# A change to a kernel

A Trainium2 kernel in raw Bass. Each change is traced through the code before it is run; then its result is given, and at the end why.

## The inputs

The reference program's inputs, by name, type and shape:

~~~text
x: float32 [6250, 256]
src: int32 [200000]
dst: int32 [200000]
L0_gnn_W: float32 [256, 256]
L0_gnn_b: float32 [256]
L0_mix_Wqkv: float32 [768, 256]
L0_mix_ln1_g: float32 [256]
L0_mix_ln1_b: float32 [256]
L0_mix_W1: float32 [256, 256]
L0_mix_b1: float32 [256]
L0_mix_W2: float32 [256, 256]
L0_mix_b2: float32 [256]
L0_mix_ln2_g: float32 [256]
L0_mix_ln2_b: float32 [256]
L0_ffn_gate_w: float32 [256, 8]
L0_ffn_gate_b: float32 [8]
L0_ffn_w1: float32 [8, 256, 1024]
L0_ffn_b1: float32 [8, 1024]
L0_ffn_w2: float32 [8, 1024, 256]
L0_ffn_b2: float32 [8, 256]
~~~

## The kernel

This version passes the check below. Parts that the changes do not touch are left out, as marked.

~~~python
from contextlib import ExitStack
import numpy as np
import concourse.bass as bass
from concourse import mybir
from concourse.alu_op_type import AluOpType as ALU
F32 = mybir.dt.float32
F16 = mybir.dt.float16
BF16 = mybir.dt.bfloat16
I32 = mybir.dt.int32
I16 = mybir.dt.int16
ACTF = mybir.ActivationFunctionType
AX = mybir.AxisListType
N = 6250
D = 256
E = 200000
NT = 49
LAST = N - 48 * 128
EP, EC = 125, 1600
NR = 12493
PT = 25
# ... lines 21 to 24 left out
PAIR = 2
N_GATHER = 22
PSUB = (10, 10, 10, 10, 10, 10, 4)
NX, NF, CAP = 8, 1024, 977
RW = 272
ST = 8
SLAST = CAP - 7 * 128
PARTS = ((0, 1, 2, 3), (4,), (5, 6, 7))
# ... lines 33 to 38 stand in the diff
GROUPS = [list(range(4 * g, 4 * g + 4)) for g in range(11)] + [[44, 45, 46], [47, 48]]
ORDER_M = 'gfmohcdb'
VNORM = 2000
EARLY = 8
GCOST = 1.8
ORD = 0
SLACK_W = 1000
MID = 4
IF_TAIL = 1000
EPS = 1e-5
HUGE = 10 ** 6
C_ID, C_TRI, C_BD, C_E977, C_DESC, C_TOK, C_IOTA, C_2G, C_SEL, C_TILE = 0, 128, 256, 388, 396, 404, 453, 581, 606, 608
C_END = 633
class Lines:
    def __init__(self):
        self.times, self.T, self.dma, self.only = {}, None, 0, None
class Line:
    def __init__(self, lines, eng, sem):
        self.lines, self.eng, self.sem, self.n, self.seen, self.t = lines, eng, sem, 0, {}, 0
    def wait(self, w):
# ... lines 59 to 65 left out
        self.t = max(self.t, at(self.lines, w))
        if self.seen.get(sem.num, 0) < v and self.lines.only in (None, self):
            self.eng.wait_ge(sem, v)
            self.seen[sem.num] = v
    def do(self, waits, fn, ns=80):
        self.wait(waits)
        self.n += 1
        self.t += ns
        if self.lines.only in (None, self):
            fn(self.eng).then_inc(self.sem, 1)
        self.lines.times[self.sem.num, self.n] = self.t + 120
        return (self.sem, self.n)
    def raw(self, waits, fn):
        self.wait(waits)
        if self.lines.only in (None, self):
            fn(self.eng)
    def dma(self, waits, fn, lane, ns=60, busy=300):
        self.wait(waits)
        lane.n += 16
        self.t += ns
        if self.lines.only in (None, self):
            fn(self.eng).then_inc(lane.sem, 16)
        if busy is not None:
            self.lines.dma = max(self.t + 1300, self.lines.dma) + busy
        self.lines.times[lane.sem.num, lane.n] = self.lines.dma + 900 if busy is not None else self.t + 3500
        return (lane.sem, lane.n)
# ... lines 92 to 113 left out
def latest(*waits):
    last, rest = {}, list(waits)
# ... lines 116 to 122 left out
def at(lines, w):
    if not w:
        return 0
    if isinstance(w, int):
        return w
    if isinstance(w, list):
        return max(at(lines, v) for v in w)
    return lines.times.get((w[0].num, w[1]), 0)
# ... lines 131 to 133 left out
def run(lines, streams, background=()):
    while any(st.steps for st in streams):
# ... lines 136 to 156 left out
def bcast(ap, shape):
    return ap.to_broadcast(shape)
def build(nc, x, src, dst, gW, gb, wqkvT, ln1g, ln1b, cols, w1T, w2T, b2, ln2g, ln2b,
          gw, gateb, ew1, eb1, ew2, eb2, cst, sel, out):
    es = ExitStack()
    with es:
        def sb(name, shape, dt=F32):
# ... lines 164 to 170 left out
        cd = nc.dram_tensor("cd", (E,), I32).ap()
        buf = nc.dram_tensor("moebuf", (NX * CAP, RW), F32).ap()
        lines = Lines()
        V, A, T, G, S = (Line(lines, e, sem(n)) for e, n in (
            (nc.vector, "vec"), (nc.scalar, "act"), (nc.tensor, "pe"), (nc.gpsimd, "pool"), (nc.sync, "sp")))
        lines.T = T
        CS = sb("cs", [128, C_END])
        idf = CS[:, C_ID:C_ID + 128]
        twog = CS[:, C_2G:C_2G + PT]
# ... lines 180 to 183 left out
        ones32 = sb("ones32", [128, 128])
        onesb = sb("onesb", [65, 128], BF16)
        iotaE = sb("iotaE", [128, 128, 12], F16)
        R1 = sb("r1", [128, 12544])
        R2 = sb("r2", [128, 12544])
        R3 = sb("r3", [128, 12544])
# ... lines 190 to 192 left out
        wq16 = sb("wq16", [128, 2, 2, 768], F16)
        dI = R1[:, 0:EC + 1].bitcast(I32)
        sI = R1[0:EP, 1712:1712 + EC].bitcast(I32)
        cmI = R1[0:EP, 3424:3424 + EC].bitcast(I32)
        cm16 = cmI.bitcast(I16).rearrange("p (c h) -> p c h", h=2)
        unI = R1[:, 11610:11610 + EC // 2].bitcast(F16)
        cmp5 = R1[:, 5136:7636].rearrange("p (t c) -> p t c", t=PT)
        A16 = R1[:, 7800:9400].bitcast(F16).rearrange("p (t c) -> p t c", t=PT)
        T16, T16n, D16 = (R1[:, c:c + 101].bitcast(F16).rearrange("p (h c) -> p h c", h=2) for c in (9400, 9502, 9604))
        scrI = R1[:, 9706:9906].bitcast(I32)
        s1t = R1[0:EP, 9906:9906 + PT]
        hh = R1[:, 9932:9933]
        iota16 = R1[:, 9940:10004].bitcast(F16)
        dif = R1[:, 10010:10010 + EC].bitcast(I32)
        Gt = R1[:, :].bitcast(F16).rearrange("p (j c) -> p j c", j=NT)
        X = R2[:, :].rearrange("p (j c) -> p j c", j=NT)
# ... lines 209 to 218 left out
        U = g4(R2[:, take(1024):o])
# ... lines 220 to 230 left out
        wgf = k2(R3[:, 642:1154])
        wg16 = R3[:, 1154:1666].bitcast(F16).rearrange("p (h k f) -> p h k f", h=2, k=2)
        wqf = k2(R3[:, 1666:3202])
# ... lines 234 to 264 left out
        W = R4[:, 0:128 * PT].bitcast(I32).rearrange("p (t c) -> p t c", t=PT)
# ... lines 266 to 279 left out
        w2 = sb("w2", [128, 2, D])
        gws = sb("gws", [128, 2, NX])
        BD = sb("BD", [128, 2, 132])
        g1r = sb("g1r", [128, D])
        g2r = sb("g2r", [128, D])
        b2r = sb("b2r", [128, D])
        gbr = sb("gbr", [128, D])
# ... lines 287 to 289 left out
        mv = sb("mv", [128, NT, 2])
        st6 = sb("st6", [128, 8, 6])
        tbl = sb("tbl", [128, 10, NT])
        tb = {k: tbl[:, i, :] for i, k in enumerate(("ve", "r", "deg", "dinv", "gs", "dsc", "epv", "t0", "nm", "t1"))}
        nti = sb("nti", [128, NT], I32)
        nti2 = sb("nti2", [128, NT], I32)
        ptb = sb("ptb", [128, 8, PT])
        idx2 = sb("idx2", [128, PT], I32)
        sm = sb("sm", [128, 32])
        srow = sb("srow", [1, 112])
        smi = sb("smi", [1, 50], I32)
        flg = sb("flg", [1, 1], I32)
        cnt = sb("cnt", [1, 8], I32)
        flb = sb("flb", [128, 1])
        scl = sb("scl", [128, 6])
# ... lines 305 to 307 left out
        nb = sb("nb", [128, 3, 4])
        nt4 = sb("nt4", [128, 3, 4])
        nti4 = sb("nti4", [128, 3, 4], I32)
        zd = [sb(f"zd{i}", [128, 8]) for i in range(2)]
        gt = sb("gt", [128, 4, 4, 8])
        gt4 = sb("gt4", [128, 6, 4])
        oh16 = sb("oh16", [128, 4, 8], F16)
# ... lines 315 to 328 stand in the diff
            t = V.do([waits, V.do([waits], lambda e: e.memset(b[:, 0:n], 0.0))], lambda e: e.tensor_copy(h[:, 0:n], f[:, 0:n]), 200)
            for p in (0, 32, 64):
                yield [t]
                t = V.do([t], lambda e: e.tensor_copy(b[p:p + m, 0:n], h[p:p + m, 0:n]), 140)
                if p < 64:
                    yield [t]
                    t = V.do([t], lambda e: e.tensor_tensor(f[:, 0:n], f[:, 0:n], h[:, 0:n], ALU.subtract), 336)
# ... lines 336 to 338 left out
        def nv(n):
            return 70 + int(1.04 * n)
        def nh(n):
            return 70 + int(0.52 * n)
        def na(n, ap=0):
            return 60 + int(0.84 * n) + 93 * ap
        def n4(n):
            return max(110, int(1.68 * n))
        def n1(n):
            return max(27, int(0.42 * n))
        l_c, l_s, l_w, l_wq, l_wg = (lane(n) for n in ("l_c", "l_s", "l_w", "l_wq", "l_wg"))
        l_z = [lane(f"l_z{i}") for i in range(3)]
        l_e, l_e2, l_cd = lane("l_e"), lane("l_e2"), lane("l_cd")
        l_x = [lane(f"l_x{i}") for i in range(7)]
# ... lines 353 to 364 stand in the diff
                t_xl.append(S.dma([], lambda e: e.dma_start(
                    X[:, 8 * i:8 * i + 8, :], x[1024 * i:1024 * (i + 1), :].rearrange("(j p) c -> p j c", p=128)), l_x[i],
                    busy=2900))
# ... lines 368 to 373 stand in the diff
               V.do([], lambda e: e.tensor_copy(tri16[:, :], CS[:, C_TRI:C_TRI + 128])),
               V.do([], lambda e: e.memset(ones16[:, :], 1.0)),
               V.do([], lambda e: e.memset(ones32[:, :], 1.0)),
               V.do([], lambda e: e.memset(onesb[:, :], 1.0)),
               V.do([], lambda e: e.memset(sm[:, :], 0.0)),
               V.do([], lambda e: e.memset(ohs[:, :], 0.0))]
# ... lines 380 to 393 stand in the diff
            load_x0(i)
        t_sel = A.dma([], lambda e: e.dma_start(SEL, sel), l_s, busy=700)
        for dstt, srct in ((w1, w1T), (w2, w2T), (gws, gw)):
            A.dma([], lambda e: e.dma_start(dstt[:, :, :], wk(srct)), l_w)
        A.dma([], lambda e: e.dma_start(colp[:, :, :], cols), l_w)
        for t_, v in ((g1r, ln1g), (g2r, ln2g), (b2r, ln2b), (gbr, gb)):
            A.dma([], lambda e: e.dma_start(t_[:, :], v.partition_broadcast(128)), l_w)
# ... lines 401 to 404 left out
        t_w = A.dma([], lambda e: e.dma_start(eb1s[:, :, :], eb1), l_w, busy=3500)
        tI1, tI2 = scrI[0:EP, 0:100], scrI[0:EP, 100:200]
        d16 = dI[0:EP, 0:EC].rearrange("p (a b) -> p a b", b=16)[:, :, 0]
        V.do([t_d], lambda e: e.tensor_scalar(tI1, d16, 63, None, ALU.bitwise_and))
        t1 = V.do([], lambda e: e.tensor_scalar(tI2, d16, 8128, None, ALU.bitwise_and))
        t3 = V.do([], lambda e: e.tensor_copy(hh[0:EP, :], dI[0:EP, 0:1]))
        V.do([t1], lambda e: e.tensor_copy(T16[0:EP, 1, 0:100], tI1))
        V.do([], lambda e: e.tensor_copy(T16[0:EP, 0, 0:100], tI2))
        t1 = V.do([t3], lambda e: e.tensor_scalar(hh[0:EP, :], hh[0:EP, :], 0.5, None, ALU.mult))
        t1 = V.do([t1], lambda e: e.memset(hh[0:1, :], -1.0))
        V.do([], lambda e: e.memset(T16[0:EP, 0, 100:101], 0.0))
        t2 = V.do([], lambda e: e.tensor_copy(T16[0:EP, 1, 100:101], CS[0:EP, C_TOK:C_TOK + 1]))
        t1 = V.do([t1], lambda e: e.tensor_scalar(s1t, CS[0:EP, C_TILE:C_TILE + PT], -1.0, hh[0:EP, 0:1], ALU.mult, ALU.add))
        t2 = V.do([t2], lambda e: e.tensor_scalar(T16n[0:EP, :, :], T16[0:EP, :, :], -1.0, None, ALU.mult))
        for h in range(2):
            T.do([t2, t_c], lambda e: e.matmul(P[0][0:EP, 101 * h:101 * h + 101], id16[0:EP, 0:EP], T16[0:EP, h, :], start=True, stop=False))
# ... lines 421 to 478 stand in the diff
                for k in range(2):
                    tb1 = T.do([t_w, fp[3]], lambda e: e.matmul(
                        P[3][:, 200 + 4 * fc:201 + 4 * fc], w1[:, k, 128 * fc:128 * fc + 128], colp[:, k, 1:2],
                        start=k == 0, stop=k == 1))
            for fc in range(2):
                fp[3] = V.do([tb1], lambda e: e.tensor_tensor(
                    colp[:, fc, 3:4], P[3][:, 200 + 4 * fc:201 + 4 * fc], colp[:, fc, 2:3], ALU.add))
# ... lines 486 to 489 left out
        dgc = sb("dgc", [128, 4, PT])
        junk = [sb(f"junk{i}", [128, 128], F16) for i in range(4)]
        last_junk = [None] * 4
        ntwog = ptb[:, 0, :]
        t_ng = V.do([t_csl], lambda e: e.tensor_scalar(ntwog, twog, -1.0, -0.5, ALU.mult, ALU.add))
        def counts_stream():
            for t_ in range(PT):
                yield lambda: [ind[t_ // 5]] if t_ // 5 in ind else None
                yield room()
                t = last_junk[t_ % 2] = V.do([ind[t_ // 5], last_junk[t_ % 2]], lambda e: e.tensor_scalar(
                    junk[t_ % 2][:, :], W16[:, t_, :, 1], twog[:, t_:t_ + 1], 0.0, ALU.is_lt, ALU.add, accum_out=dgc[:, 0, t_:t_ + 1]), 265)
                jk = 2 + t_ % 2
                ta = last_junk[jk] = A.do([ind[t_ // 5], last_junk[jk], t_ng], lambda e: e.activation(
                    junk[jk][:, :], W16[:, t_, :, 1], ACTF.Sign, bias=ntwog[:, t_:t_ + 1], accum_out=dgc[:, 1, t_:t_ + 1]), 293)
            flow["cn"] = [t, ta]
            t_cn = V.do([ta], lambda e: e.tensor_scalar(dgc[:, 1, :], dgc[:, 1, :], -0.5, 64.0, ALU.mult, ALU.add))
# ... lines 506 to 512 stand in the diff
                t_uns = T.do([t_un, fp[0]], lambda e: e.matmul(
                    P[0][0:100, 256:257], unI[0:EP, c:c + 100], ones16[0:EP, 0:1], start=c == 0, stop=c + 100 == EC))
            for h in range(2):
                n = PT - h
                o_ = P[0][:, 32 * h:32 * h + n]
                T.do([t, t_sel, fp[0]], lambda e: e.matmul(o_, SEL[:, 128 * h:128 * h + 128], dgc[:, 2, 0:n], start=True, stop=False), 60)
                T.do([t], lambda e: e.matmul(o_, SEL[:, 256 + 128 * h:384 + 128 * h], dgc[:, 3, 0:n], start=False, stop=False), 60)
                T.do([t], lambda e: e.matmul(o_, SEL[:, 258 + 128 * h:386 + 128 * h], ptb[:, 6, 0:n], start=False, stop=h == 0), 60)
                if h:
                    T.do([t], lambda e: e.matmul(o_, SEL[:, 514:642], ptb[:, 6, 1:PT], start=False, stop=True), 60)
            for h in range(2):
                t = T.do([ts_], lambda e: e.matmul(P[0][0:1, 64 + 32 * h:64 + 32 * h + PT], CS[:, C_SEL + h:C_SEL + h + 1],
                                                 ptb[:, 6, :], start=True, stop=True))
            yield [t_cn]
            t_ = V.do([t_cn], lambda e: e.tensor_tensor(ptb[:, 5, :], W16[:, :, 127, 1], twog, ALU.subtract))
            t_ = V.do([t_], lambda e: e.tensor_scalar(ptb[:, 5, :], ptb[:, 5, :], 1.0, None, ALU.is_le))
            t_ = V.do([], lambda e: e.tensor_scalar(ptb[:, 4, :], ptb[:, 2, :], float(NR - 1), None, ALU.is_lt))
            t_ = V.do([t_], lambda e: e.tensor_tensor(ptb[:, 7, :], ptb[:, 5, :], ptb[:, 4, :], ALU.mult))
            t_ = V.do([t_], lambda e: e.tensor_reduce(sm[:, 4:5], ptb[:, 7, :], AX.X, ALU.add))
            yield [t, t_]
            V.do([t], lambda e: e.tensor_copy(sm[0:100, 3:4], P[0][0:100, 256:257]))
            t_ = V.do([(V.sem, V.n)], lambda e: e.tensor_tensor(sm[:, 5:6], sm[:, 4:5], sm[:, 3:4], ALU.add))
            t = T.do([t_], lambda e: e.matmul(P[0][0:1, 128:129], sm[:, 5:6], ones32[:, 0:1], start=True, stop=True))
            yield [t]
            V.do([t], lambda e: e.tensor_scalar(deg[:, 0:NT:2], P[0][:, 0:PT], 1.0, None, ALU.add))
            t_deg = V.do([], lambda e: e.tensor_scalar(deg[:, 1:NT:2], P[0][:, 32:32 + PT - 1], 1.0, None, ALU.add))
            V.do([], lambda e: e.tensor_copy(srow[:, 0:NT:2], P[0][0:1, 64:64 + PT]))
            V.do([], lambda e: e.tensor_copy(srow[:, 1:NT:2], P[0][0:1, 96:96 + PT - 1]))
# ... lines 541 to 547 stand in the diff
            t = V.do([t], lambda e: e.tensor_scalar(srow[:, 107:108], srow[:, 106:107], float(CAP_E), None, ALU.is_gt))
            t = V.do([t], lambda e: e.tensor_tensor(srow[:, 108:109], srow[:, 107:108], srow[:, 110:111], ALU.add))
            t_f = V.do([t], lambda e: e.tensor_scalar(srow[:, 109:110], srow[:, 108:109], 0.0, 20000.0, ALU.is_gt, ALU.mult))
            flow["fl"] = V.do([t_f], lambda e: e.tensor_copy(flg[:, :], srow[:, 109:110]))
            flow["sb"] = V.do([], lambda e: e.tensor_scalar(smi[0:1, 0:NT], srow[:, 0:NT], float(E - CAP_E), None, ALU.min))
# ... lines 553 to 573 stand in the diff
            j = len(x_next)
            return [flow["ln", j // 8], fr] if j < NT and ("ln", j // 8) in flow else None
        def g_gate():
            j = len(g_next)
            return [t_xt[j], flow["gs"]] if j < NT and j in t_xt and "fb" in flow and "wg" in flow else None
        def tile_stream(i):
            bk = (0, 2, 3, 7)[i]
            xb = xnb[i]
            fr = None
            if i == 0:
                yield lambda: [] if "fb" in flow else None
            while len(g_next) < NT:
                yield lambda: [fp[bk], g_gate()] if g_gate() else [fp[bk], x_gate(fr)] if x_gate(fr) else (
                    [] if len(g_next) == NT else None)
                if g_gate():
                    j = len(g_next)
                    g_next.append(j)
                    for k in range(2):
                        for a, b in PASSES:
                            t = T.do([t_xt[j], fp[bk], flow["wg"]], lambda e: e.matmul(
                                P[bk][:, 0:256], xnT[:, j, a, k, :], wg16[:, b, k, :],
                                start=k == 0 and a == 0 and b == 0, stop=k == 1 and a == 1), 107)
                    yield [t]
                    th = A.do([t, flow["gs"], flow["cn"], t_cd], lambda e: e.activation(
                        Gt[:, j, 0:D], P[bk][:, 0:256], ACTF.Copy, scale=tb["gs"][:, j:j + 1]), na(256, 1))
                    yield [th]
                    g_done[j] = fp[bk] = V.do([th], lambda e: e.scalar_tensor_tensor(
                        Gt[:, j, D:2 * D], P[bk][:, 0:256], tb["gs"][:, j:j + 1], Gt[:, j, 0:D], ALU.mult, ALU.subtract), nv(320))
                elif x_gate(fr):
                    j = len(x_next)
                    x_next.append(j)
                    if j < 12:
                        tx = A.do([flow["ln", j // 8], fr], lambda e: e.activation(
                            xb, X[:, j, :], ACTF.Identity, bias=tb["nm"][:, j:j + 1], scale=tb["r"][:, j:j + 1]), na(256, 2))
                    else:
                        tx = G.do([flow["ln", j // 8], fr], lambda e: e.tensor_scalar(
                            xb, X[:, j, :], tb["r"][:, j:j + 1], tb["nm"][:, j:j + 1], ALU.mult, ALU.add), 540)
                    yield [tx, fp[bk]]
                    for k in range(2):
                        fr = T.do([tx, fp[bk]], lambda e: e.transpose(
                            P[bk][:, 128 * k:128 * k + 128], xb[:, 128 * k:128 * k + 128], idf), 109)
                    yield [fr]
                    th = A.do([fr], lambda e: e.activation(
                        xnT[:, j, 0, :, :], k2(P[bk][:, 0:256]), ACTF.Copy, scale=1024.0), na(256))
                    yield [th]
                    t_xt[j] = fp[bk] = V.do([th], lambda e: e.scalar_tensor_tensor(
                        xnT[:, j, 1, :, :], k2(P[bk][:, 0:256]), 1024.0, xnT[:, j, 0, :, :], ALU.mult, ALU.subtract), nv(256))
        def gd_stream():
            for i in range(7):
                js = range(7 * i, 7 * i + 7)
                yield lambda: [g_done[j] for j in js] if all(j in g_done for j in js) else None
                t_gd.append(S.dma([g_done[j] for j in js], lambda e: e.dma_start(
                    gd[896 * i:896 * (i + 1), :].rearrange("(j p) c -> p j c", p=128), Gt[:, 7 * i:7 * i + 7, :]), l_g[i], busy=2550))
            flow["G"] = t_gd[-1]
# ... lines 628 to 639 left out
        def decode_stream():
# ... lines 641 to 646 left out
            for q in range(13):
                ts = range(2 * q, min(2 * q + 2, PT))
                n = len(ts)
                sl = slice(ts[0], ts[-1] + 1)
# ... lines 651 to 660 left out
                tk = V.do([tq, ti], lambda e: e.scalar_tensor_tensor(f2(tK16), f2(tI), 2.0, f2(tQ), ALU.mult, ALU.add), nv(256))
# ... lines 662 to 681 left out
        def kv_stream(i):
# ... lines 683 to 688 left out
            t1 = V.do([], lambda e: e.memset(v1[i][:, :, 128:129], 1.0))
# ... lines 690 to 721 left out
        def q_stream(i):
# ... lines 723 to 729 left out
            while len(q_next) < 26:
# ... lines 731 to 734 left out
                if not (all(j in t_xt for j in tiles) and "wq" in flow and at(lines, fr_q) <= lines.T.t):
# ... lines 736 to 740 left out
                for k in range(2):
                    for a, b in PASSES:
                        tq = T.do([fr_q, flow["wq"], [t_xt[j] for j in tiles]], lambda e: e.matmul(
                            P[bk][:, 0:n].rearrange("p (j n) -> p j n", j=nt), wq16[:, b, k, 128 * fc:128 * fc + 128],
# ... lines 745 to 750 left out
                yield room(A)
                A.do([tq, fr_qe, flow["qi"]], lambda e: e.activation(qE[i][:, 0:n], P[bk][:, 0:n], ACTF.Exp, scale=qi), na(n, 1))
                fr_q = A.do([], lambda e: e.activation(qR[i][:, 0:n], P[bk][:, 0:n], ACTF.Relu, scale=qi), na(n, 1))
                yield [fr_q, fr_qo]
                yield room()
                fr_qe = V.do([fr_q, fr_qo], lambda e: e.scalar_tensor_tensor(
                    qo[i][:, 0:n], qE[i][:, 0:n], 1.0, qR[i][:, 0:n], ALU.min, ALU.add), nv(n))
                fr_qo = S.dma([fr_qe], lambda e: e.dma_start(qd[fc, :, 512 * g:512 * g + n], qo[i][:, 0:n]), l_q, busy=730)
# ... lines 759 to 761 left out
            fp[bk] = fr_q
        def kv_end():
            yield lambda: [fr_kp] if not left["kv"] and not left["q"] and "G" in flow else None
            qi = scl[:, 2:3]
            done = (T.sem, T.n)
            for k in range(2):
                V.do([fr_kp], lambda e: e.tensor_scalar(BD[:, k, 0:128], P[1][:, 129 * k:129 * k + 128], qi, None, ALU.mult))
                tk = V.do([], lambda e: e.tensor_copy(sm[:, 20 + k:21 + k], P[1][:, 129 * k + 128:129 * k + 129]))
            for k in range(2):
                ta = V.do([tk], lambda e: e.tensor_tensor(BD[:, k, 0:128], BD[:, k, 0:128], CS[:, C_BD:C_BD + 128], ALU.mult))
                t = V.do([ta], lambda e: e.tensor_scalar(
                    BD[:, k, 128:132], CS[:, C_BD + 128:C_BD + 132], sm[:, 20 + k:21 + k], None, ALU.mult))
            t_rec = V.do([done], lambda e: e.memset(rec[:, :, :], 0.0))
            flow["kv"] = [t, done, (A.sem, A.n), t_rec]
# ... lines 776 to 782 stand in the diff
        fbank = (0, 2, 4, 5, 6, 7)
        def flat(arr, i):
            return arr[bass.ds(i * EP, EP)].rearrange("(p c) -> p c", c=1)
        def fb_sp(e):
            r = e.value_load(flg[0:1, 0:1])
            with e.If(r > 0):
                start(e)
                with e.Fori(0, EC) as i:
                    e.wait_ge(fb["gosp"], 1)
                    e.sem_clear(fb["gosp"])
                    e.dma_start(fI[1][0:EP, :], flat(dst, i)).then_inc(fb["ds"], 16)
# ... lines 794 to 798 left out
                for q in range(PASS_N):
                    with e.Fori(0, EC) as i:
# ... lines 801 to 803 left out
                        e.dma_start(fI[1][0:EP, :], flat(dst, i)).then_inc(fb["ds"], 16)
            e.end_ifs()
        def fb_pool(e):
            r = e.value_load(flg[0:1, 0:1])
            with e.If(r > 0):
                start(e)
                e.wait_ge(fb["gw"], 1)
                for q in range(PASS_N):
                    with e.Fori(0, EC) as i:
# ... lines 813 to 861 left out
        def fb_vec(e):
            r = e.value_load(flg[0:1, 0:1])
            with e.If(r > 0):
# ... lines 865 to 878 left out
                with e.Fori(0, EC) as _:
# ... lines 880 to 886 left out
                    e.tensor_scalar(fHo[0:EP, 128:177], iotaE[0:EP, 0:NT, 0], fK[1][0:EP, :], None, ALU.is_equal).then_inc(fb["oh"], 1)
# ... lines 888 to 922 left out
                        step(e.tensor_scalar(fT[:, :], half(i), tb["dinv"][:, t:t + 1], 1.0 / 512, ALU.mult, ALU.mult))
# ... lines 924 to 931 left out
        before = [*t_gd, t_iE, (A.sem, A.n), (T.sem, T.n), (V.sem, V.n)]
# ... lines 933 to 946 left out
        slack[0] = SLACK_M
# ... lines 948 to 960 left out
        def take_acc(b, waits, acc):
            acc_ready[b] = V.do([waits, fr_t8[place(b)], flow["t8"]], lambda e: e.scalar_tensor_tensor(
                t8[:, place(b), :], acc, tb["dsc"][:, b:b + 1], gbr[:, :], ALU.mult, ALU.add), nv(320))
            return acc_ready[b]
        def self_loop(b, acc, waits):
            for h in range(2):
                t = T.do([waits, t_fbd], lambda e: e.matmul(
                    acc, id16[:, :], Gt[:, b, D * h:D * h + D], start=h == 0, stop=False), n1(256))
            return t
        def gather_streams():
# ... lines 971 to 1017 left out
            def sums():
# ... lines 1019 to 1023 left out
                for i, (bi, s) in enumerate(subs):
                    b = GB[bi]
                    c0 = sum(SUB[:s])
                    for c in range(0, SUB[s], PAIR):
# ... lines 1028 to 1030 left out
                        for u in range(PAIR):
                            for h in range(2):
                                tm = T.do([t_gat[k], t_oh[i]], lambda e: e.matmul(
# ... lines 1034 to 1047 left out
        def dense_streams():
# ... lines 1049 to 1070 left out
            def first():
# ... lines 1072 to 1074 left out
                for di in range(len(DB)):
# ... lines 1076 to 1078 left out
                    for s in range(len(PSUB)):
                        i = di * len(PSUB) + s
                        for c0 in range(0, PSUB[s], 5):
# ... lines 1082 to 1085 left out
                            for c in range(n):
                                tm = T.do([t_o[i], fr_ps[bk]], lambda e: e.matmul(
# ... lines 1088 to 1096 left out
            def second():
# ... lines 1098 to 1100 left out
                for di in range(len(DB)):
# ... lines 1102 to 1104 left out
                    for j in range(NT):
                        for h in range(2):
                            tm = T.do([t_C[di]], lambda e: e.matmul(
# ... lines 1108 to 1132 left out
        def norm(i, nt, waits, eps_table=None):
            if eps_table is None:
                t = V.do(waits, lambda e: e.tensor_scalar(vb[:, i, 0:nt], mvb[i][:, 0:nt, 1], EPS, None, ALU.add))
            else:
                t = V.do(waits, lambda e: e.tensor_tensor(vb[:, i, 0:nt], mvb[i][:, 0:nt, 1], eps_table, ALU.add))
            t = yield from rsqrt([t], rb[:, i, 0:nt], vb[:, i, 0:nt], nt4[:, i, 0:nt], nti4[:, i, 0:nt])
            return V.do([t], lambda e: e.scalar_tensor_tensor(nb[:, i, 0:nt], mvb[i][:, 0:nt, 0], -1.0, rb[:, i, 0:nt], ALU.mult, ALU.mult))
        def mix_stream():
# ... lines 1141 to 1151 left out
            for g in range(13):
# ... lines 1153 to 1165 left out
                for u, j in enumerate(ts):
# ... lines 1167 to 1177 left out
                    tz = V.do([td, fr_nz[i]], lambda e: e.tensor_tensor(
# ... lines 1179 to 1183 left out
                    tu = V.do([tz, txg, fr_U], lambda e: e.scalar_tensor_tensor(
                        U[:, u, :], xg[gi][:, u, :], mv[:, j, 0:1], nz[i], ALU.subtract, ALU.add), nv(320))
                    fr_nz[i] = tu
                    ta = V.do([tu], lambda e: e.bn_stats(st6[:, u, :], U[:, u, :]), nv(256))
                    ta = V.do([ta], lambda e: e.bn_aggr(mvb[0][:, u, :], st6[:, u, :]))
# ... lines 1189 to 1192 left out
                txs = [A.do([t], lambda e: e.activation(U[:, u, :], U[:, u, :], ACTF.Identity,
                                                        bias=nb[:, 0, u:u + 1], scale=rb[:, 0, u:u + 1]), na(300, 2)) for u in range(nt)]
# ... lines 1195 to 1208 left out
                for fc in range(2):
                    yield lambda: [te, side_next()]
                    si, bank = side_bank()
                    for k in range(2):
                        th = T.do([te, fr_side[si]], lambda e: e.matmul(
# ... lines 1214 to 1218 left out
                for u, j in enumerate(ts):
# ... lines 1220 to 1226 left out
                    tz = V.do([ty, ts1], lambda e: e.tensor_tensor(U[:, u, :], py, s1[:, u, :], ALU.add), nv(256))
                    fr_side[si] = [tz]
                    ta = V.do([tz], lambda e: e.bn_stats(st6[:, u, :], U[:, u, :]), nv(256))
                    ta = V.do([ta], lambda e: e.bn_aggr(mvb[1][:, u, :], st6[:, u, :]))
# ... lines 1231 to 1233 left out
                txs = [A.do([t], lambda e: e.activation(s1[:, u, :], U[:, u, :], ACTF.Identity,
                                                        bias=nb[:, 1, u:u + 1], scale=rb[:, 1, u:u + 1]), na(300, 2)) for u in range(nt)]
                fr_U = txs[-1]
                yield [txs[-1]]
                tm = V.do([txs[-1]], lambda e: e.tensor_tensor(
                    s1[:, 0:nt, :], s1[:, 0:nt, :], bcast(g2r[:, :].unsqueeze(1), [128, nt, D]), ALU.mult), nv(256 * nt))
                tm = V.do([tm], lambda e: e.tensor_tensor(
# ... lines 1241 to 1244 left out
        def finish_stream():
# ... lines 1246 to 1253 left out
            for g in range(13):
# ... lines 1255 to 1262 left out
                tx = V.do([xg_ready[g], [acc_ready[j] for j in ts], fr_rec], lambda e: e.scalar_tensor_tensor(
# ... lines 1264 to 1267 left out
                for u in range(nt):
                    ta = V.do([tx], lambda e: e.bn_stats(st6[:, u, :], rc[:, u, 0:256]), nv(256))
                    ta = V.do([ta], lambda e: e.bn_aggr(mvb[2][:, u, :], st6[:, u, :]))
# ... lines 1271 to 1326 left out
                ta = V.do([], lambda e: e.tensor_reduce(gt[:, 3, 0, :], oh16[:, 0:nt, :].rearrange("p t x -> p x t"), AX.X, ALU.add))
# ... lines 1328 to 1347 left out
        WA = [[half16(R1, 4096 * i + 1024 * h, 2048, 2) for h in range(2)] for i in range(3)]
# ... lines 1349 to 1353 left out
        HF = [R3[:, 8192 + 512 * i:8704 + 512 * i] for i in range(3)] + [R4[:, 2176:2688]]
# ... lines 1355 to 1363 left out
        MX = R3[:, 12304:12310]
        SC = [R3[:, 12312 + 24 * i:12336 + 24 * i] for i in range(3)]
        B1 = [R3[:, 12384 + 8 * i:12392 + 8 * i] for i in range(3)]
        HT = [R2[:, 4 * CAP * h:4 * CAP * (h + 1)].bitcast(F16).rearrange("p (f n) -> p f n", f=8) for h in range(2)]
# ... lines 1368 to 1405 left out
        def prep_x(x_, tiles):
# ... lines 1407 to 1409 left out
            for v in range(len(tiles) + 2):
# ... lines 1411 to 1427 left out
                pv = P[pb][:, 0:256].rearrange("p (k n) -> p k n", k=2)[:, :, 0:n]
# ... lines 1429 to 1448 left out
        def prep_w():
# ... lines 1450 to 1458 left out
            tm = V.do([free0], lambda e: e.tensor_tensor(b2of, CS[0:72, C_ID:C_ID + 8], CS[0:72, C_ID + 32:C_ID + 40], ALU.add))
            flow["b2of"] = V.do([tm], lambda e: e.tensor_tensor(b2of, b2of, CS[0:72, C_ID + 64:C_ID + 72], ALU.add))
            for x_ in range(NX):
# ... lines 1462 to 1465 left out
                for q, st, key in ((0, SA, "a"), (1, SB, "b")):
                    for h in range(2):
# ... lines 1468 to 1470 left out
                        sq[h] = A.do([w[key], fw["MX"][0], fw["WA"][i], sq[h]], lambda e: e.activation(
                            WA[i][0][:, h, :].rearrange("p (a c) -> p a c", a=kk), st[:, kk * h:kk * h + kk, :], ACTF.Square,
                            accum_out=MX[:, 3 * h + q:3 * h + q + 1]), na(1024))
# ... lines 1474 to 1530 left out
        def expert(x_, p):
# ... lines 1532 to 1574 left out
            for s in tiles:
# ... lines 1576 to 1592 left out
                def send(waits, n, ii, i4, s, f_):
                    fw["EW"][ii] = V.do(waits, lambda e: e.copy_predicated(
# ... lines 1595 to 1601 left out
            if p:
                G.raw([(l_opt.sem, l_opt.n)], lambda e: e.dma_reset(range(l_opt.sem.num, l_opt.sem.num + 1)))
                G.raw([], lambda e: e.sem_clear(l_opt.sem))
# ... lines 1605 to 1641 left out
        run(lines, [s for k in ORDER_M for s in order[k]], [weights, rows2])
        free1.extend([(T.sem, T.n), (V.sem, V.n), (A.sem, A.n), (G.sem, G.n), tok_out, tok_sc])
# ... lines 1644 to 1647 left out
        slack[0] = SLACK_E
# ... lines 1649 to 1678 left out
        wqkvT=np.ascontiguousarray(a["L0_mix_Wqkv"].T), ln1g=a["L0_mix_ln1_g"], ln1b=a["L0_mix_ln1_b"],
# ... lines 1680 to 1699 left out
~~~

## The check

Each version is built for the chip and then run in the instruction-level simulator with its race detector on. The run must end, and the outputs must be finite and agree with the reference within bounds. A version can fail by a data race, a semaphore race, a deadlock, NaN or inf, wrong values, a read of memory that it has not written, or a refusal by the build. The simulator fills memory that was never written with NaN and refuses most reads of bytes that still belong to an earlier tile.

## Change 1, to the kernel above

~~~diff
--- before.py
+++ after.py
@@ -33,6 +33,7 @@
 PASS_T = 12
 PASS_N = -(-NT // PASS_T)
 SLACK = 2000
+SLACK_S = 300
 SLACK_M = 4000
 SLACK_E = 4000
 VLEAD = -1000
@@ -315,14 +316,25 @@
         ohs = sb("ohs", [128, 8], F16)
         slot = [sb(f"slot{i}", [128, 4], I32) for i in range(2)]
         P = [es.enter_context(nc.psum_tensor(f"ps{i}", [128, 512], F32)) for i in range(8)]
+        fillers = [[], []]
+        def fill():
+            for q in fillers:
+                if q and at(lines, q[0][0]) <= V.t + 60:
+                    q.pop(0)[1]()
+                    return
         def rsqrt(waits, y, v, a, yi):
             t = V.do(waits, lambda e: e.tensor_scalar(yi, v.bitcast(I32), 1, None, ALU.arith_shift_right))
+            fill()
             yield [t]
             t = V.do([t], lambda e: e.tensor_scalar(y.bitcast(I32), yi, -1.0, float(0x5f3759df), ALU.mult, ALU.add))
             for _ in range(3):
+                fill()
                 t = V.do([t], lambda e: e.tensor_tensor(a, y, y, ALU.mult))
+                fill()
                 t = V.do([t], lambda e: e.scalar_tensor_tensor(a, a, -0.5, v, ALU.mult, ALU.mult))
+                fill()
                 t = V.do([t], lambda e: e.scalar_tensor_tensor(y, a, 1.5, y, ALU.add, ALU.mult))
+            fill()
             yield [t]
             return t
         def split_rows(waits, f, h, b, n, m=1):
@@ -353,12 +365,10 @@
         wk = lambda v: v.rearrange("(k p) f -> p k f", p=128)
         t_dz = G.do([], lambda e: e.memset(dI[:, EC:EC + 1], HUGE))
         t_x0 = V.do([], lambda e: e.memset(X[:, 48, :], 0.0), nv(256))
-        S.dma([t_dz], lambda e: e.dma_start(dI[0:EP - 1, :], bass.AP(dst.tensor, 0, [[EC, EP - 1], [1, EC + 1]])), l_e)
-        t_d = S.dma([], lambda e: e.dma_start(dI[EP - 1:EP, 0:EC], dst[(EP - 1) * EC:E].rearrange("(p c) -> p c", p=1)), l_e, busy=2400)
+        S.dma([t_dz], lambda e: e.dma_start(dI[EP - 1:EP, 0:EC], dst[(EP - 1) * EC:E].rearrange("(p c) -> p c", p=1)), l_e, busy=20)
+        t_d = S.dma([], lambda e: e.dma_start(dI[0:EP - 1, :], bass.AP(dst.tensor, 0, [[EC, EP - 1], [1, EC + 1]])), l_e, busy=2200)
         t_csl = A.dma([], lambda e: e.dma_start(CS[:, :], cst), l_c)
         t_s = A.dma([], lambda e: e.dma_start(sI, src.rearrange("(p c) -> p c", p=EP)), l_e2, busy=2200)
-        t_wg = A.dma([], lambda e: e.dma_start(wgf, wk(gW)), l_wg, busy=700)
-        t_wq = A.dma([], lambda e: e.dma_start(wqf, wk(wqkvT)), l_wq, busy=2200)
         t_xl = []
         def load_x0(i):
             if i < 6:
@@ -368,6 +378,8 @@
             else:
                 t_xl.append(S.dma([t_x0], lambda e: e.dma_start(X[0:LAST, 48, :], x[6144:N, :]), l_x[6]))
         load_x0(0)
+        t_wq = A.dma([], lambda e: e.dma_start(wqf, wk(wqkvT)), l_wq, busy=2200)
+        t_wg = A.dma([], lambda e: e.dma_start(wgf, wk(gW)), l_wg, busy=700)
         V.do([], lambda e: e.memset(id16s[:, 0:2], 0.0))
         t_c = [V.do([t_csl], lambda e: e.tensor_copy(id16[:, :], idf)),
                V.do([], lambda e: e.tensor_copy(iota16, CS[:, C_IOTA:C_IOTA + 128])),
@@ -380,14 +392,13 @@
         t_zr = G.do([], lambda e: e.memset(zrow[:, :], 0.0))
         t_zr = G.do([t_zr], lambda e: e.memset(zrow[:, 258:259].bitcast(I32), HUGE))
         t_rz = V.do([], lambda e: e.memset(R6[0:65, 0:520], 0.0), 500)
-        t_iE = G.do([t_csl], lambda e: e.tensor_copy(iotaE[:, :, :], bcast(CS[:, C_IOTA:C_IOTA + 128].unsqueeze(2), [128, 128, 12])), 5200)
         flow, ind, t_xt = {}, {}, {}
         t_gd = []
         fp = [None] * 8
-        tcc = [G.do([t_d], lambda e: e.tensor_copy(cm16[:, :, 1], dI[0:EP, 0:EC]), 1500),
+        tcc = [G.do([t_d], lambda e: e.tensor_copy(cm16[:, :, 1], dI[0:EP, 0:EC]), 5460),
                A.do([t_s], lambda e: e.activation(cm16[:, :, 0], sI, ACTF.Copy), na(EC))]
         t_cd = S.dma([tcc], lambda e: e.dma_start(cd.rearrange("(p c) -> p c", p=EP), cmI), l_cd, busy=2200)
-        t_dif = G.do([t_d], lambda e: e.tensor_tensor(dif[0:EP, :], dI[0:EP, 0:EC], dI[0:EP, 1:EC + 1], ALU.subtract), 3500)
+        t_iE = G.do([t_csl], lambda e: e.tensor_copy(iotaE[:, :, :], bcast(CS[:, C_IOTA:C_IOTA + 128].unsqueeze(2), [128, 128, 12])), 5200)
         load_x0(1)
         for i in range(2, 7):
             S.wait(t_xl[i - 2])
@@ -421,58 +432,83 @@
             t2 = T.do([], lambda e: e.matmul(P[0][0:EP, 101 * h:101 * h + 101], sh16[0:EP, 0:EP], T16n[0:EP, h, :], start=False, stop=True))
         fp[0] = t_df = V.do([t2], lambda e: e.tensor_copy(D16[0:EP, :, :], P[0][0:EP, 0:202].rearrange("p (h c) -> p h c", h=2)))
         sbank = (0, 2, 3, 7, 5)
-        for q in range(5):
-            for t_ in range(5 * q, 5 * q + 5):
-                ta = V.do([t1], lambda e: e.tensor_scalar(A16[0:EP, t_, :], iota16[0:EP, :], s1t[:, t_:t_ + 1], None, ALU.is_gt), 93)
-                for h in range(2):
-                    tm = T.do([ta, t_df], lambda e: e.matmul(
-                        P[sbank[q]][:, 101 * (t_ % 5):101 * (t_ % 5) + 101], A16[0:EP, t_, :], D16[0:EP, h, :], start=h == 0, stop=h == 1), 45)
-            fp[sbank[q]] = tm
-        for q in range(5):
-            sl, bk = slice(5 * q, 5 * q + 5), sbank[q]
-            pv = P[bk][:, 0:505].rearrange("p (t c) -> p t c", t=5)
-            tc = V.do([fp[bk]], lambda e: e.tensor_tensor(
-                cmp5[:, sl, :], pv[:, :, 0:100], bcast(twog[:, sl].unsqueeze(2), [128, 5, 100]), ALU.is_lt), nv(500))
-            fp[bk] = t = V.do([], lambda e: e.tensor_scalar(ptb[:, 4, sl], pv[:, :, 100], 100.0, None, ALU.mult))
-        tc = V.do([tc], lambda e: e.tensor_reduce(ptb[:, 2, :], cmp5, AX.X, ALU.add), nv(2500))
-        tc = V.do([tc], lambda e: e.tensor_scalar(ptb[:, 3, :], ptb[:, 2, :], 1.0, 0.0, ALU.subtract, ALU.max))
-        tc = V.do([tc], lambda e: e.tensor_tensor(ptb[:, 4, :], ptb[:, 4, :], ptb[:, 3, :], ALU.add))
-        tc = V.do([tc], lambda e: e.tensor_scalar(ptb[:, 2, :], ptb[:, 4, :], float(NR - 1), 0.0, ALU.min, ALU.max))
-        tc = V.do([tc], lambda e: e.tensor_copy(idx2[:, :], ptb[:, 2, :]))
         l_wn = [lane(f"l_wn{i}") for i in range(5)]
-        for t_ in range(PT):
-            ind[t_ // 5] = G.dma([tc, t_cd], lambda e: e.indirect_dma_start(
-                W[:, t_, :], None, cd.rearrange("(a b) -> a b", b=16),
-                bass.IndirectOffsetOnAxis(ap=idx2[:, t_:t_ + 1], axis=0)), l_wn[t_ // 5], 1040, None)
-        def spread(waits, mx, k, bk, c, tmp, res):
-            t = T.do([waits, fp[bk]], lambda e: e.matmul(P[bk][0:k, c:c + 128], mx, idf, start=True, stop=True), 214)
-            t = V.do([t], lambda e: e.tensor_reduce(tmp[0:k, 0:1], P[bk][0:k, c:c + 128], AX.X, ALU.max), nv(128))
-            t = V.do([t], lambda e: e.tensor_scalar(tmp[0:k, 1:1 + k], CS[0:k, C_ID:C_ID + k], tmp[0:k, 0:1], None, ALU.mult))
-            t = T.do([t], lambda e: e.matmul(P[bk][:, c:c + k], ones32[0:k, :], tmp[0:k, 1:1 + k], start=True, stop=True))
-            fp[bk] = V.do([t], lambda e: e.tensor_copy(res, P[bk][:, c:c + k]))
-            return fp[bk]
+        def starts_of(t_):
+            bk = sbank[t_ // 5]
+            ta = V.do([t1], lambda e: e.tensor_scalar(A16[0:EP, t_, :], iota16[0:EP, :], s1t[:, t_:t_ + 1], None, ALU.is_gt), 164)
+            for h in range(2):
+                fp[bk] = T.do([ta, t_df], lambda e: e.matmul(
+                    P[bk][:, 101 * (t_ % 5):101 * (t_ % 5) + 101], A16[0:EP, t_, :], D16[0:EP, h, :], start=h == 0, stop=h == 1), 80)
+        def search_stream():
+            fillers[0].extend(([t1], lambda t_=t_: starts_of(t_)) for t_ in range(PT))
+            while fillers[0]:
+                yield lambda: V.t - SLACK_S
+                fill()
+            flow["found"] = True
+            for q in range(5):
+                sl, bk = slice(5 * q, 5 * q + 5), sbank[q]
+                pv = P[bk][:, 0:505].rearrange("p (t c) -> p t c", t=5)
+                yield lambda: V.t - SLACK_S
+                tc = V.do([fp[bk]], lambda e: e.tensor_tensor(
+                    cmp5[:, sl, :], pv[:, :, 0:100], bcast(twog[:, sl].unsqueeze(2), [128, 5, 100]), ALU.is_lt), nv(500))
+                fp[bk] = V.do([], lambda e: e.tensor_scalar(ptb[:, 4, sl], pv[:, :, 100], 100.0, None, ALU.mult))
+            yield lambda: V.t - SLACK_S
+            tc = V.do([tc], lambda e: e.tensor_reduce(ptb[:, 2, :], cmp5, AX.X, ALU.add), nv(2500))
+            fill()
+            tc = V.do([tc], lambda e: e.tensor_scalar(ptb[:, 3, :], ptb[:, 2, :], 1.0, 0.0, ALU.subtract, ALU.max))
+            tc = V.do([tc], lambda e: e.tensor_tensor(ptb[:, 4, :], ptb[:, 4, :], ptb[:, 3, :], ALU.add))
+            tc = V.do([tc], lambda e: e.tensor_scalar(ptb[:, 2, :], ptb[:, 4, :], float(NR - 1), 0.0, ALU.min, ALU.max))
+            tc = V.do([tc], lambda e: e.tensor_copy(idx2[:, :], ptb[:, 2, :]))
+            for t_ in range(PT):
+                ind[t_ // 5] = G.dma([tc, t_cd], lambda e: e.indirect_dma_start(
+                    W[:, t_, :], None, cd.rearrange("(a b) -> a b", b=16),
+                    bass.IndirectOffsetOnAxis(ap=idx2[:, t_:t_ + 1], axis=0)), l_wn[t_ // 5], 1040, None)
+            flow["dif"] = G.do([t_d], lambda e: e.tensor_tensor(dif[0:EP, :], dI[0:EP, 0:EC], dI[0:EP, 1:EC + 1], ALU.subtract), 3500)
+            slack[0] = SLACK
+            flow["wn"] = True
         PASSES = ((0, 0), (0, 1), (1, 0))
-        slack = [SLACK]
+        slack = [SLACK_S]
+        scr = [R3[:, c:c + 256] for c in (4866, 5122, 5378)]
+        fr_scr = [None] * 3
+        def scratch():
+            fr_scr.append(fr_scr.pop(0))
+            scr.append(scr.pop(0))
+            return fr_scr[-1]
         def room(q=V):
             return lambda: q.t - slack[0]
         def operands_stream():
-            yield [t_wg, t_wq]
-            yield room()
-            V.do([t_wg], lambda e: e.tensor_reduce(sm[:, 6:7], wgf, AX.XY, ALU.max, apply_absolute_value=True), nv(512))
-            t = V.do([t_wq], lambda e: e.tensor_reduce(sm[:, 7:8], wqf, AX.XY, ALU.max, apply_absolute_value=True), nv(1536))
+            t = None
+            for c, (tw, w) in enumerate(((t_wg, wgf), (t_wq, wqf))):
+                yield [tw]
+                yield room(A)
+                t = A.do([tw, t_c, t, *fr_scr], lambda e: e.activation(
+                    (R3[:, 4866:5122], R3[:, 4866:5634])[c].bitcast(BF16).rearrange("p (k f) -> p k f", k=2), w, ACTF.Square, accum_out=sm[:, 6 + c:7 + c]), na(w.shape[1] * w.shape[2]))
+                fr_scr[:] = [t] * 3
             yield [t]
-            t = spread([t], sm[:, 6:8], 2, 1, 0, sm[:, 8:11], sm[:, 12:14])
-            t = V.do([t], lambda e: e.tensor_scalar(sm[:, 12:14], sm[:, 12:14], 1e-18, 1e18, ALU.max, ALU.min))
-            t = V.do([t], lambda e: e.tensor_scalar(scl[:, 0:2].bitcast(I32), sm[:, 12:14].bitcast(I32), 0x7f800000, None, ALU.bitwise_and))
+            t = V.do([t], lambda e: e.tensor_scalar(sm[:, 6:8], sm[:, 6:8], 1e34, None, ALU.min))
+            yield [t]
+            t = T.do([t, fp[1]], lambda e: e.matmul(P[1][:, 0:2], ones32[:, :], sm[:, 6:8], start=True, stop=True), 110)
+            yield [t]
+            t = fp[1] = V.do([t], lambda e: e.tensor_scalar(scl[:, 0:2], P[1][:, 0:2], 1e-36, 1e36, ALU.max, ALU.min))
+            fill()
+            t = V.do([t], lambda e: e.tensor_scalar(
+                scl[:, 0:2].bitcast(I32), scl[:, 0:2].bitcast(I32), 24, 23, ALU.arith_shift_right, ALU.logical_shift_left))
+            fill()
+            t = V.do([t], lambda e: e.tensor_scalar(scl[:, 0:2].bitcast(I32), scl[:, 0:2].bitcast(I32), float(64 << 23), None, ALU.add))
+            fill()
             t_sw = V.do([t], lambda e: e.tensor_scalar(scl[:, 4:6].bitcast(I32), scl[:, 0:2].bitcast(I32), -1.0, float(268 << 23), ALU.mult, ALU.add))
-            V.do([], lambda e: e.tensor_scalar(scl[:, 3:4].bitcast(I32), scl[:, 0:1].bitcast(I32), float(-6 * 2 ** 23), None, ALU.add))
+            V.do([], lambda e: e.tensor_scalar(scl[:, 3:4].bitcast(I32), scl[:, 0:1].bitcast(I32), float(-10 * 2 ** 23), None, ALU.add))
             flow["qi"] = V.do([], lambda e: e.tensor_scalar(scl[:, 2:3].bitcast(I32), scl[:, 1:2].bitcast(I32), float(-24 * 2 ** 23), None, ALU.add))
-            yield room()
-            th = A.do([t_sw], lambda e: e.activation(wq16[:, 0, :, :], wqf, ACTF.Copy, scale=scl[:, 5:6]), na(1536, 1))
-            th = G.do([th], lambda e: e.tensor_scalar(wqf, wqf, scl[:, 5:6], 0.0, ALU.mult, ALU.add), 1600)
-            flow["wq"] = G.do([th], lambda e: e.tensor_tensor(wq16[:, 1, :, :], wqf, wq16[:, 0, :, :], ALU.subtract), 3300)
+            t = []
+            for k in range(2):
+                yield room(A)
+                th = A.do([t_sw], lambda e: e.activation(wq16[:, 0, k, :], wqf[:, k, :], ACTF.Copy, scale=scl[:, 5:6]), na(768, 1))
+                t.append(V.do([th], lambda e: e.scalar_tensor_tensor(wq16[:, 1, k, :], wqf[:, k, :], scl[:, 5:6], wq16[:, 0, k, :], ALU.mult, ALU.subtract), nv(768)))
+            flow["wq"] = t
+            yield lambda: [] if "wn" in flow else None
             yield room()
             th = A.do([t_sw], lambda e: e.activation(wg16[:, 0, :, :], wgf, ACTF.Copy, scale=scl[:, 4:5]), na(512, 1))
+            yield [th]
             flow["wg"] = V.do([th], lambda e: e.scalar_tensor_tensor(wg16[:, 1, :, :], wgf, scl[:, 4:5], wg16[:, 0, :, :], ALU.mult, ALU.subtract), nv(560))
         def mix_weights():
             for fc in range(2):
@@ -506,7 +542,7 @@
             deg = tb["deg"]
             ts_ = V.do([t_cn], lambda e: e.scalar_tensor_tensor(ptb[:, 6, :], ptb[:, 2, :], 16.0, dgc[:, 0, :], ALU.mult, ALU.add))
             t = V.do([t_cn], lambda e: e.tensor_tensor(dgc[:, 2, :], dgc[:, 1, :], dgc[:, 0, :], ALU.subtract))
-            t_un = A.do([t_dif], lambda e: e.activation(unI[0:EP, :], dif[0:EP, :], ACTF.Relu), na(EC))
+            t_un = A.do([flow["dif"]], lambda e: e.activation(unI[0:EP, :], dif[0:EP, :], ACTF.Relu), na(EC))
             t = V.do([ts_, t], lambda e: e.scalar_tensor_tensor(dgc[:, 3, :], ptb[:, 6, :], -1.0, dgc[:, 2, :], ALU.mult, ALU.subtract))
             yield [t_un, t, fp[0]]
             for c in range(0, EC, 100):
@@ -541,7 +577,7 @@
             V.do([], lambda e: e.memset(srow[:, NT:NT + 1], float(E)))
             fp[0] = t_v0 = V.do([], lambda e: e.tensor_copy(srow[:, 110:111], P[0][0:1, 128:129]))
             t_dinv = yield from rsqrt([t_deg], tb["dinv"], deg, tb["t0"], nti[:, :])
-            flow["gs"] = V.do([t_dinv], lambda e: e.tensor_scalar(tb["gs"], tb["dinv"], 2.0 ** -18, None, ALU.mult))
+            flow["gs"] = V.do([t_dinv], lambda e: e.tensor_scalar(tb["gs"], tb["dinv"], 2.0 ** -14, None, ALU.mult))
             flow["dsc"] = V.do([flow["qi"]], lambda e: e.tensor_scalar(tb["dsc"], tb["dinv"], scl[:, 3:4], None, ALU.mult))
             t = V.do([t_v0], lambda e: e.tensor_tensor(srow[:, 56:56 + NT], srow[:, 1:NT + 1], srow[:, 0:NT], ALU.subtract))
             t = V.do([t], lambda e: e.tensor_reduce(srow[:, 106:107], srow[:, 56:56 + NT], AX.X, ALU.max))
@@ -553,21 +589,49 @@
             yield [t_f]
             t_m3 = T.do([t_f, fp[0]], lambda e: e.matmul(P[0][:, 404:405], ones32[0:1, :], srow[:, 109:110], start=True, stop=True))
             flow["fb"] = fp[0] = V.do([t_m3], lambda e: e.tensor_copy(flb[:, :], P[0][:, 404:405]))
+        def stats(j):
+            fr_st[j % 8] = V.do([t_xl[j // 8], t_x0, fr_st[j % 8]], lambda e: e.bn_stats(st6[:, j % 8, :], X[:, j, :]), nv(256))
+        fr_st = [None] * 8
         def ln_stream():
+            yield [t_xl[0]]
+            sl = slice(0, 8)
+            ta = None
+            for j in range(8):
+                yield room(A)
+                ta = A.do([t_xl[0], scratch(), t_c], lambda e: e.activation(scr[-1], X[:, j, :], ACTF.Copy, accum_out=tb["t1"][:, j:j + 1]), na(256))
+                fr_scr[-1] = ta
+            yield [ta]
+            t = V.do([ta], lambda e: e.tensor_scalar(tb["nm"][:, sl], tb["t1"][:, sl], -1.0 / D, None, ALU.mult))
+            V.do([], lambda e: e.tensor_scalar(mv[:, sl, 0], tb["t1"][:, sl], 1.0 / D, None, ALU.mult))
+            yield [t]
+            for j in range(8):
+                yield room(A)
+                ta = A.do([t, scratch()], lambda e: e.activation(
+                    scr[-1], X[:, j, :], ACTF.Square, bias=tb["nm"][:, j:j + 1], accum_out=mv[:, j, 1:2]), na(256, 1))
+                fr_scr[-1] = ta
+            yield [ta]
+            t = V.do([ta], lambda e: e.tensor_scalar(tb["ve"][:, sl], mv[:, sl, 1], 1.0 / D, EPS, ALU.mult, ALU.add))
             for i in range(7):
-                js = range(8 * i, min(8 * i + 8, NT))
-                sl = slice(js[0], js[-1] + 1)
-                yield [t_xl[i]]
-                for j in js:
-                    yield room()
-                    ta = V.do([t_xl[i], t_x0], lambda e: e.bn_stats(st6[:, j % 8, :], X[:, j, :]), nv(256))
-                for j in js:
-                    t = V.do([ta], lambda e: e.bn_aggr(mv[:, j, :], st6[:, j % 8, :]))
-                t = V.do([t], lambda e: e.tensor_scalar(tb["ve"][:, sl], mv[:, sl, 1], EPS, None, ALU.add))
+                if i:
+                    yield [t_xl[i]]
+                    while fillers[1]:
+                        yield room()
+                        fillers[1].pop(0)[1]()
+                    for j in js:
+                        t = V.do([fr_st[j % 8]], lambda e: e.bn_aggr(mv[:, j, :], st6[:, j % 8, :]))
+                        fr_st[j % 8] = t
+                    t = V.do([t], lambda e: e.tensor_scalar(tb["ve"][:, sl], mv[:, sl, 1], EPS, None, ALU.add))
+                if i < 6:
+                    js = range(8 * i + 8, min(8 * i + 16, NT))
+                    fillers[1].extend(([t_xl[j // 8]], lambda j=j: stats(j)) for j in js)
                 t = yield from rsqrt([t], tb["r"][:, sl], tb["ve"][:, sl], tb["t1"][:, sl], nti2[:, sl])
                 V.do([t], lambda e: e.tensor_scalar(tb["epv"][:, sl], tb["ve"][:, sl], EPS, None, ALU.mult))
-                t = V.do([], lambda e: e.scalar_tensor_tensor(tb["nm"][:, sl], mv[:, sl, 0], -1.0, tb["r"][:, sl], ALU.mult, ALU.mult))
+                if i:
+                    t = V.do([], lambda e: e.scalar_tensor_tensor(tb["nm"][:, sl], mv[:, sl, 0], -1.0, tb["r"][:, sl], ALU.mult, ALU.mult))
+                else:
+                    t = V.do([ta], lambda e: e.tensor_tensor(tb["nm"][:, sl], tb["nm"][:, sl], tb["r"][:, sl], ALU.mult))
                 flow["ln", i] = t
+                sl = slice(js[0], js[-1] + 1)
         l_g = [lane(f"l_g{i}") for i in range(7)]
         g_done, x_next, g_next = {}, [], []
         def x_gate(fr):
@@ -776,7 +840,7 @@
         background = [Stream(s) for s in (
             decode_stream(), *(kv_stream(i) for i in range(3)), *(q_stream(i) for i in range(4)), zeros_stream(), kv_end())]
         run(lines, [Stream(s) for s in (
-            operands_stream(), counts_stream(), gd_stream(), ln_stream(), *(tile_stream(i) for i in range(4)))], background)
+            search_stream(), operands_stream(), counts_stream(), gd_stream(), ln_stream(), *(tile_stream(i) for i in range(4)))], background)
         t_fl, t_sb = flow["fl"], flow["sb"]
         deg = tb["deg"]
         fb = {n: sem("fb_" + n) for n in ("ix", "ds", "gosp", "gopl", "gat", "gdn", "oh", "pe", "pin", "pout", "v", "hd", "gd", "gw", "done")}
~~~

### Trace

1. The hunks, in order.
- `SLACK_S = 300`, plus `fillers` and `fill()`, which is called inside `rsqrt`.
- The two `dI` loads swap order on `l_e`. The `wgf` and `wqf` loads move after `load_x0(0)`.
- `t_iE` moves after `tcc`. `t_dif` leaves this place.
- The search (A16, banks 0, 2, 3, 7, 5, cmp5, idx2, W gathers, dif) becomes `search_stream`. `spread` goes.
- Weight scales come from sums of squares, through scratch `R3[:, 4866:5634]` and bank 1. `wq16` is made by ACT and VectorE.
- `t_un` waits `flow["dif"]`. The scales become `2^-14` and `2^-10`.
- `ln_stream` takes group 0 on ACT and the other groups through `stats(j)` fillers. The stream list gains `search_stream()`.

2. Loads. The one-row DMA waits `t_dz`, and the second follows it on the sync queue, so it is issued after that wait. Together they give `l_e` 32, and `t_d` is that value. The Trainium skill (DMA: Bandwidth & Descriptors) says only the full count shows landing, and 32 is the total of both. Column EC of row 124 stays HUGE, because that row's DMA writes 0:EC. `wgf` and `wqf` have their own lanes, waited as `tw`.

3. Is `fill` safe inside `rsqrt`? The inserted work writes A16 and PSUM, or st6. `rsqrt` uses its own y, a and yi, and each dependent step carries its wait. The lambdas bind `t_=t_` and `j=j`, and `V.do` calls its function at once, so no loop variable goes stale.

4. Search, first trip t_=0: VectorE writes A16[:,0] after t1. Two matmuls wait `[ta, t_df]` and write P[0] columns 0:101, start then accumulate. t_df read P[0] before. Middle trip t_=12: bank 3, columns 202:303. Last, t_=24: bank 5, columns 404:505. Each `starts_of` is one unbroken step, so no two groups are open in one bank. The compare for bank q waits `fp[bk]`, the last matmul there.

5. Can the `while fillers[0]` loop spin for ever? `fill` needs `at(t1) <= V.t + 60`. After t1 VectorE issues the T16n operation, and the D16 copy waits for TensorE, so V.t passes t1's time. It ends.

6. Can another stream take a search bank between its matmuls and its compare? `tile_stream` 1 to 3 use banks 2, 3, 7 and gate on `fp[bk]` and `("ln", 0) in flow`. Nothing there tests `found` or `wn`, and `fp[bk]` may still be only a matmul's tick. The order rests on the modelled times. By the printed `dma` formula the indices land near 4.4 us and x group 0 near 9 to 10 us. Group 0 then needs 8 copies at 275 ns and 8 squares at 368 ns on ACT, about 5 us, then an rsqrt, so ln 0 is near 16 to 17 us. The search starts near 8 us: 25 x 164 ns is 4.1 us, and five compares near 0.7 us bring it to about 15.5 us. Once a compare is emitted, `fp[bk]` is a VectorE tick and the transposes wait it. The margin is a microsecond or more; `run`'s choice rule is left out.

7. Bank 3 is also used by the mix weights, at columns 200 to 205. Their caller is left out. If they come first, their last read is an earlier VectorE operation than `ta`, which starts_of's matmuls wait on. If later, they wait `fp[3]`.

8. idx2 to gathers: all wait `[tc, t_cd]`. `flow["dif"]` is set in the same step as the last `ind`, so counts cannot reach `flow["dif"]` unset. dif reads dI. Gt overwrites R1 only after `flow["gs"]`, which follows the matmuls over unI, which follow `t_un`, which follows dif. That chain orders dI, dif and unI against Gt.

9. Operands. `wgf` is [128,2,256]; 256 words as bf16 give 512 elements, [2,256]. `wqf` gives 1536, [2,768]. Shapes agree. `sm` was zeroed within `t_c`, which is waited. ones32 was set earlier on VectorE than the awaited tick. P[1] columns 0:2 wait `fp[1]`.

10. Scale arithmetic. A sum with exponent 127+2m gives 63+m after the shift by 24, and plus 64 gives 127+m, so s = 2^m; an odd one gives 2^(m+1). So norm < 1.42 s. Weights are scaled by 2^14/s, at most about 23200, below fp16's limit. A typical weight of norm/256 becomes 64, and its residual stays well resolved. Undo for q: 2^14 x 2^10 is 2^24, matching -24. For G: 2^-14 x 2^-10 is 2^-24, matching. An LN row of norm 16 gives at most 16 x 1.42 x 1024, near 23200, within fp16. Immediates 64<<23 and 268<<23 are exact in fp32, as are the multiples of 2^23. The VectorE page of the Trainium skill on raw-bit mode makes the shifts exact.

11. `wq16` half 1 reads wqf on VectorE after `th`, and ACT had waited the DMA before it. `flow["wq"]` as a list is accepted by `at` and is used within wait lists.

12. Group 0 statistics. `scratch()` rotates both lists together, and its argument is evaluated before the lambda uses `scr[-1]`. Sum, then nm = -mean, then squares with bias nm, then ve = sum/256 + EPS. nm times r gives the old value. mv[...,0] is written. mv[...,1] holds a sum for these eight; the printed later reader takes only column 0. Other occupants of R3 at 4866 are left out.

13. Groups 1 to 6. At i=0 js becomes 8..15, queued after group 0, and sl follows. At i=5 js is 48 alone, and at i=6 `fr_st[0]` feeds its bn_aggr. New fillers are queued only after the old group's bn_aggr, so st6 is free.

14. `while fillers[1]: yield room(); fillers[1].pop(0)` checks before the yield. Could another stream's `fill()` empty the list in between, so pop raises? Candidates are the operands' three fills and the dinv rsqrt. The latter needs 25 gathers at 1040 ns and comes long after the x loads, when ln should be finished. The operands' fills come while group 1 is starting. It needs three or fewer items left at that moment; possible, not shown.

15. `spread` is removed. Its printed caller is gone; callers in left-out lines cannot be seen. Within the printed lines, prep_w already uses Square with accum_out.

16. Weighing: no certain fault. The riskiest access is the tile transposes into banks 2, 3 and 7, held by `fp[bk]` once the compares are emitted and by the modelled lead of the search before that. Next is the pop on an emptied list. The forecast is a pass; were it to fail, overwritten search banks giving wrong values, or a build error, would come first.

Verdict before the run: it passes the check (chance of passing: 75 in 100).

### Result

The version passed the check.

## Why change 1 passed

A near version read memory that it had not written, or went out of bounds:

~~~text
RuntimeError: Attempt to read data for sbuf tensor mv (id: 31) accessed memory that's uninitialized
~~~

From that version to this one:

~~~diff
--- before.py
+++ after.py
@@ -603,4 +603,5 @@
             yield [ta]
             t = V.do([ta], lambda e: e.tensor_scalar(tb["nm"][:, sl], tb["t1"][:, sl], -1.0 / D, None, ALU.mult))
+            V.do([], lambda e: e.tensor_scalar(mv[:, sl, 0], tb["t1"][:, sl], 1.0 / D, None, ALU.mult))
             yield [t]
             for j in range(8):
~~~

Group 0 of the layer norm no longer goes through `bn_aggr`, which used to fill both columns of `mv[:, j, :]`. In the new path ACT sums each row into `tb["t1"]`, VectorE makes the negated mean in `tb["nm"]` as `tb["t1"]` times `-1.0 / D`, and ACT puts only the sum of squared deviations into `mv[:, j, 1:2]`. Column 0 of tiles 0 to 7 is not needed inside `ln_stream`: for i = 0, `nm` is multiplied by `r` directly. It is needed far later, in `mix_stream`, where `scalar_tensor_tensor` subtracts `mv[:, j, 0:1]` from the row `xg[gi][:, u, :]`.

The line that keeps this right is `mv[:, sl, 0], tb["t1"][:, sl], 1.0 / D`, with `sl = slice(0, 8)`. Groups 1 to 6 (tiles 8 to 48) still get both columns from `bn_aggr`. The near version differs by that line alone, and its message names `mv` as uninitialized. The message names no reader; likely it is the `mix_stream` one. That reader waits on `tz`, a later tick of the same VectorE semaphore, so the mean has been written by then.

The deciding rule, that every byte a VectorE instruction reads must have been written, is the checker's. On a chip the near version would likely subtract leftover SBUF bytes (not run).

The trace in hindsight. The forecast was right. Step 12 decided it with "mv[...,0] is written" and found the later reader of column 0, but it did not say that this write is the only source for tiles 0 to 7, and step 16 ranked other places as riskiest.

Step 14 is false in "Candidates are the operands' three fills and the dinv rsqrt": `search_stream` also calls `fill()`, in its `while fillers[0]` loop and after the `tensor_reduce`, and either can pop from `fillers[1]`. Step 6 is slightly off in "the indices land near 4.4 us": with the wait on `t_dz`, the printed `dma` formula gives about 4.7 us, which does not change its argument.

Steps 6 and 14 rest on modelled times and on `run`, whose body is left out; step 7 on an unseen caller, step 12 on unseen R3 occupants, step 15 on unseen callers. The pass shows that the build met no empty pop and that the simulated order of the search banks held; it settles nothing about a chip.

To carry over. When a statistic moves from an instruction that writes a whole pair (`bn_aggr` into mean and variance) to separate ones, list every later reader of each column, in other streams too, and find the new write for each slice.
